# A change to a kernel

A Trainium2 kernel in raw Bass. Each change is traced through the code before it is run; then its result is given, and at the end why.

## The inputs

From the reference program:

~~~python
kernel_name = 'mk_perceiver_d1_seqx_r2_18a80c'
~~~

The reference program's inputs, by name, type and shape:

~~~text
x: float32 [4, 128, 512]
ctx_768: float32 [4, 2048, 384]
L0_xattn_Wq: float32 [512, 512]
L0_xattn_bq: float32 [512]
L0_xattn_Wk: float32 [384, 512]
L0_xattn_bk: float32 [512]
L0_xattn_Wv: float32 [384, 512]
L0_xattn_bv: float32 [512]
L0_attn_W_dq: float32 [512, 128]
L0_attn_W_uq: float32 [128, 512]
L0_attn_q_ln_g: float32 [128]
L0_attn_q_ln_b: float32 [128]
L0_attn_W_dkv: float32 [512, 128]
L0_attn_W_ukv: float32 [128, 1024]
L0_attn_kv_ln_g: float32 [128]
L0_attn_kv_ln_b: float32 [128]
L0_attn_W_o: float32 [512, 512]
L0_ffn_gate_w: float32 [16, 512]
L0_ffn_bias_e: float32 [16]
L0_ffn_up_w: float32 [16, 256, 512]
L0_ffn_down_w: float32 [16, 512, 256]
L0_ffn_shared_up: float32 [1024, 512]
L0_ffn_shared_down: float32 [512, 1024]
~~~

## The kernel

This version passes the check below. Parts that the changes do not touch are left out, as marked.

~~~python
from contextlib import ExitStack
import numpy as np
import concourse.bass as bass
from concourse import mybir
P = 128
# ... lines 6 to 11 stand in the diff
SHARED_BLOCKS = 4
def layer_program(nc, x, ctx_in, wq, wkT, wv, wd, wu, woT, experts, bq, bk, bv, gate, bias_e,
                  gammas_betas, out):
    NB, S, D = x.shape
    NKEY, TD = ctx_in.shape[1:]
    DC = D // P
    TC = TD // P
    CHUNK = 512
    KT = CHUNK // P
    NCH = NKEY // CHUNK
    G = NB * NCH
    HEADS = 16
    DH = D // HEADS
    ROWS = P // DH
    HT = HEADS // ROWS
    NX = experts.shape[0]
    NE = gate.shape[2]
    NSH = NX - NE
    IC = 2
    HALF = DC * IC * P
# ... lines 32 to 37 stand in the diff
    NW = 5
    W_Q, W_K, W_V, W_D, W_O = range(NW)
    assert S == P and HALF == IC * D and NE == GROUPS * PER and wd.shape[2] == 2 * P
    assert NB == 4 and HT == 4 and ROWS == 4 and NCH == KT == 4 and NSH == SHARED_BLOCKS
    with ExitStack() as es:
        def sb(name, shape, dt=F32):
            return es.enter_context(nc.sbuf_tensor(name, shape, dt))
        def at(name, shape, offset, dt=F32):
            return nc.alloc_sbuf_tensor_at(name, shape, dt, offset=offset)
        def f32(ap):
            return ap.bitcast(F32)
        def sem(name):
            return es.enter_context(nc.semaphore(name))
        ident = sb("ident", [P, P])
        upper = sb("upper", [P, P])
# ... lines 53 to 58 stand in the diff
        bv_s = sb("bv_s", [P, D])
        gate_s = sb("gate_s", [P, DC, NE])
# ... lines 61 to 63 left out
        gb_s = sb("gb_s", [P, 2, 2])
        res = sb("res", [P, NB, D])
# ... lines 66 to 79 stand in the diff
        var = sb("var", [P, 3 * NB])
        rstd = sb("rstd", [P, 3 * NB])
# ... lines 82 to 103 left out
        aT_first = DW[:, 2 * HALF + 2 * TD:3 * HALF + 2 * TD].rearrange("p (i t) -> p i t", i=2)
        masked = sb("masked", [P, HT * P], U8)
# ... lines 106 to 111 stand in the diff
        ring_at = start
        ct_at = ring_at + RING_B
        qk_at = ct_at + CT_B
        s_at = qk_at + QK_B
        wt_at = s_at + S_B
        ring = at("ring", [P, RING, KT, TD], ring_at)
# ... lines 118 to 120 left out
        sc = at("sc", [P, 2, NKEY], s_at)
        wT = at("wT", [P, 2, CHUNK], wt_at)
# ... lines 123 to 139 stand in the diff
        r_sc = at("r_sc", [P, NB, NE], qk_at + 768)
        r_pair = at("r_pair", [P, NB * GROUPS, 6], qk_at + 1024)
# ... lines 142 to 145 left out
        r_gm = at("r_gm", [P, NB, GROUPS], qk_at + 2304)
        r_msk = at("r_msk", [P, NB, NE], qk_at + 2432)
# ... lines 148 to 162 stand in the diff
        var_ok, rstd_ok, xn_ok, xT_mm, xhi_ok, xlo_ok = (sem(n) for n in ("var_ok", "rstd_ok", "xn_ok", "xT_mm", "xhi_ok", "xlo_ok"))
        small_ok, wu_in = sem("small_ok"), sem("wu_in")
        bv_ok = sem("bv_ok")
        q_mm, qhi_ok, qlo_ok, qk_mm, qkhi_ok, qklo_ok, c_mm, c_ok = (sem(n) for n in (
            "q_mm", "qhi_ok", "qlo_ok", "qk_mm", "qkhi_ok", "qklo_ok", "c_mm", "c_ok"))
        cT_mm, cThi_ok, cTlo_ok, s_mm, s_ok, xnb_ok, w_ok, wT_mm, wT_ok, o_mm, o_ok = (sem(n) for n in (
            "cT_mm", "cThi_ok", "cTlo_ok", "s_mm", "s_ok", "xnb_ok", "w_ok", "wT_mm", "wT_ok", "o_mm", "o_ok"))
        oT_mm, oThi_ok, oTlo_ok, att_mm, down_mm, var2_ok, rstd2_ok, cqn_ok, cqT_mm, cf_ok = (sem(n) for n in (
# ... lines 171 to 185 stand in the diff
        POST = NCH - 1 + LAG + 1
        U_STEP = POST + 4
# ... lines 188 to 190 left out
        B_S, B_W, B_O, B_POST, B_A = 2, 3, 4, 5, 7
        B_ACC, B_UP = (1, B_O, B_A, B_S), ((B_POST, 0), (6, B_W))
        def rows_bank(b):
            return 1 if b < NB // 2 else B_S
        FIRST = 2
        HT_TOK = T // 2
# ... lines 197 to 202 stand in the diff
            return slice(h * HT_TOK, (h + 1) * HT_TOK)
        def t_bank(g, t):
# ... lines 205 to 213 left out
        order = sorted([(POST + 1 + NCH * b, "middle", b) for b in range(NB)] +
                       [(WO_STEP + 1 + NCH * b, "last", b) for b in range(NB)])
        norm_no = {(kind, b): NB + i for i, (_, kind, b) in enumerate(order)}
        block = es.enter_context(nc.Block())
        @block.sync
        def _(sp):
# ... lines 220 to 248 left out
            sp.wait_ge(q_mm, DC)
            sp.dma_start(wu_s[:], wu[:, :, :].rearrange("p c n -> p (c n)")).then_inc(wu_in, 16)
            sp.wait_ge(w_lo, LO_V)
# ... lines 252 to 282 stand in the diff
            nc.gpsimd.memset(ident[:], 0.0).then_inc(pool_link, 1)
            nc.gpsimd.memset(upper[:], 0.0).then_inc(pool_link, 1)
# ... lines 285 to 290 stand in the diff
            nc.gpsimd.affine_select(out=upper[:], in_=upper[:], compare_op=ALU.is_ge, fill=1.0, base=0,
                                    pattern=[[-1, P]], channel_multiplier=1).then_inc(consts, 1)
# ... lines 293 to 298 stand in the diff
            for n in range(NB):
                inverse_root(n)
            pool.wait_ge(w_hi, W_Q + 1)
            nc.gpsimd.tensor_tensor(wq_l[:, 0:HALF], raw[:, 0, 0:HALF], f32(wq_h[:, 0:HALF]), ALU.subtract).then_inc(w_lo_pool, 1)
# ... lines 303 to 307 left out
            for step in range(1, STEPS):
# ... lines 309 to 313 left out
                if (u := unit_at(step, 1)) is not None:
                    b, r = divmod(u, ROWS)
                    pool.wait_ge(hrd_ok, u + 1)
                    w3 = hw[:, u % 2, :].rearrange("p (j k) -> p j k", j=HT)
# ... lines 318 to 335 stand in the diff
            def chunk_hi(g, t):
                act_e.wait_ge(cT_mm, TC * g + t + 1)
# ... lines 338 to 349 stand in the diff
                act_e.wait_ge(up_mm, k)
                nc.scalar.activation(a, bank[half_bank(e, h)][:].rearrange("p (m t) -> p m t", m=IC), ACT.Relu).then_inc(relu_ok, 1)
                act_e.wait_ge(relu_ok, k)
                nc.scalar.activation(a, a, ACT.Square).then_inc(sq_ok, 1)
# ... lines 354 to 371 left out
            for step in range(1, STEPS):
# ... lines 373 to 403 left out
                if (b := batch_at(step, POST + 3)) is not None:
                    for i in (1, 0):
                        act_e.wait_ge(qkv_mm, 3 * b + 2 - i)
                        nc.scalar.activation(qk_s[:, i, :], bank[(B_S, B_POST)[i]][:], ACT.Identity,
                                             scale=(HSCALE, 1.0)[i]).then_inc(qkv_ok, 1)
                if (b := batch_at(step, WO_STEP + 1)) is not None:
                    rows_hi(norm_no["last", b], b, bank[rows_bank(b)])
                if step == G + 1:
                    act_e.wait_ge(s_mm, G)
                    item_hi(W_O, wo_w[:, 0, :], DC * D)
                for e in range(FIRST):
# ... lines 415 to 423 stand in the diff
                    if u >= 2:
                        act_e.wait_ge(hwT_mm, u - 1)
# ... lines 426 to 440 left out
                if (b := batch_at(step, POST + 3)) is not None:
                    act_e.wait_ge(qkv_mm, 3 * b + 3)
                    copy(v_s[:, b % 2, :], bank[B_S][:]).then_inc(qkv_ok, 1)
                if (b := batch_at(step, NCH)) is not None:
                    chunk_weights(b, 0)
# ... lines 446 to 471 stand in the diff
            links = [0]
            def link(ins):
                links[0] += 1
                ins.then_inc(dve_link, 1)
                dve.wait_ge(dve_link, links[0])
# ... lines 477 to 488 stand in the diff
                V_.tensor_scalar(var[:, n:n + 1], mv[:, n, 1:2], EPS, None, ALU.add).then_inc(var_ok, 1)
# ... lines 490 to 495 stand in the diff
            def rows_lo(n, b, src):
                dve.wait_ge(xhi_ok, n + 1)
                V_.tensor_tensor(xT_l[:, :, tok(b)], src[:, :].rearrange("p (c t) -> p c t", c=DC),
                                 f32(xT_h[:, :, tok(b)]), ALU.subtract).then_inc(xlo_ok, 1)
# ... lines 500 to 509 left out
            def inverse_sums(u):
# ... lines 511 to 528 stand in the diff
                dve.wait_ge(sq_ok, k)
                V_.tensor_copy(gh[:, e, :, half(h)], a).then_inc(ghi_ok, 1)
                dve.wait_ge(ghi_ok, k)
                V_.tensor_tensor(gl[:, e, :, half(h)], a, f32(gh[:, e, :, half(h)]), ALU.subtract).then_inc(g_ok, 1)
            def flat(t):
                return t[:].rearrange("p b e -> p (b e)")
            def ranks(dst, c1, c2, v, n):
                mine = v[:].unsqueeze(3).to_broadcast([P, NB, n, n])
                other = v[:].unsqueeze(2).to_broadcast([P, NB, n, n])
                V_.tensor_tensor(c1[:], other, mine, ALU.is_gt)
                link(V_.tensor_tensor(c2[:], other, mine, ALU.is_equal))
                link(V_.tensor_tensor(c2[:], c2[:], earlier[:, 0:n, 0:n].unsqueeze(1).to_broadcast([P, NB, n, n]), ALU.mult))
                link(V_.tensor_tensor(c1[:], c1[:], c2[:], ALU.add))
                link(V_.tensor_reduce(out=dst[:], in_=c1[:], op=ALU.add, axis=AX.X))
            def routing():
                dve.wait_ge(rexp_ok, NB)
                link(V_.tensor_scalar(flat(r_one), flat(r_exp), 1.0, None, ALU.add))
                link(V_.reciprocal(flat(r_sco), flat(r_one)))
                link(V_.tensor_tensor(r_sc[:], r_sco[:], bias_s[:].unsqueeze(1).to_broadcast([P, NB, NE]), ALU.add))
                v = r_sc[:].rearrange("p b (g e) -> p (b g) e", g=GROUPS)
                V_.tensor_tensor(r_pair[:, :, 0:3], v[:, :, 0:3], v[:, :, 1:4], ALU.add)
                V_.tensor_tensor(r_pair[:, :, 3:5], v[:, :, 0:2], v[:, :, 2:4], ALU.add)
                link(V_.tensor_tensor(r_pair[:, :, 5:6], v[:, :, 0:1], v[:, :, 3:4], ALU.add))
                link(V_.tensor_reduce(out=flat(r_gs), in_=r_pair[:], op=ALU.max, axis=AX.X))
                ranks(r_gr, r_g1, r_g2, r_gs, GROUPS)
# ... lines 554 to 567 stand in the diff
            for b in range(NB):
# ... lines 569 to 596 left out
            for step in range(1, STEPS):
# ... lines 598 to 681 left out
                for e in range(FIRST):
# ... lines 683 to 725 stand in the diff
            def split_mm(dst, a, b, start, stop):
                mm(dst, a[0], b[1], start=start, stop=False)
                mm(dst, a[0], b[0], start=False, stop=False)
                return mm(dst, a[1], b[0], start=False, stop=stop)
# ... lines 730 to 737 left out
            def chunk_T(g, t):
                if t == 0:
                    pe.wait_ge(ctx_at[g % RING], 16 * (g // RING + 1))
                before = [TC * g_ + t_ for g_ in range(g + 1) for t_ in range(TC)
# ... lines 742 to 770 left out
            for b in range(NB):
                for c in range(DC):
# ... lines 773 to 803 stand in the diff
                    o = c * IC * P + m * P
                    last = split_mm(bank[half_bank(e, h)][:, m * HT_TOK:(m + 1) * HT_TOK],
# ... lines 806 to 809 left out
            def first_experts(step):
                for e in range(FIRST):
# ... lines 812 to 819 left out
                    for b in range(2):
                        if step == DOWN_STEP[e][b]:
                            pe.wait_ge(d_lo, e + 1)
# ... lines 823 to 829 stand in the diff
                b, r = divmod(u, ROWS)
                rows = slice(r * DH, (r + 1) * DH)
                pe.wait_ge(qkv_ok, 3 * b + 2)
                before = [v for v in range(u) if hs_bank(v) == hs_bank(u)]
# ... lines 834 to 991 left out
            pe.wait_ge(rexp_ok, NB)
# ... lines 993 to 1023 stand in the diff
    a = {k: np.asarray(v) for k, v in inputs.items()}
    D = a["x"].shape[2]
# ... lines 1026 to 1028 left out
    inner = up_w.shape[1]
# ... lines 1030 to 1061 left out
~~~

## The check

Each version is built for the chip and then run in the instruction-level simulator with its race detector on. The run must end, and the outputs must be finite and agree with the reference within bounds. A version can fail by a data race, a semaphore race, a deadlock, NaN or inf, wrong values, a read of memory that it has not written, or a refusal by the build. The simulator fills memory that was never written with NaN and refuses most reads of bytes that still belong to an earlier tile.

## Change 1, to the kernel above

~~~diff
--- before.py
+++ after.py
@@ -6,6 +6,7 @@
 F32 = mybir.dt.float32
 F32R = mybir.dt.float32r
 U8 = mybir.dt.uint8
+I32 = mybir.dt.int32
 ALU = mybir.AluOpType
 ACT = mybir.ActivationFunctionType
 AX = mybir.AxisListType
@@ -32,6 +33,8 @@
     T = NB * S
     GROUPS, PER, TOP_GROUPS, TOP_K, ROUTED_SCALE = 4, 4, 2, 4, 2.5
     EPS = 1e-5
+    NS = (T * TOP_K + NE * (P - 1)) // P
+    NK = TOP_K * NB
     XSCALE = float(D) ** -0.5
     HSCALE = float(DH) ** -0.5
     RING = 7
@@ -53,6 +56,14 @@
         lowest = sb("lowest", [P, 1])
         mhalf = sb("mhalf", [P, 2])
         earlier = sb("earlier", [P, NE, NE])
+        ones = sb("ones", [P, P])
+        row_no = sb("row_no", [P, P])
+        slot_no = sb("slot_no", [P, NS])
+        slot_row = sb("slot_row", [P, NS])
+        filled = sb("filled", [P, TOP_K])
+        place_no = sb("place_no", [P, TOP_K])
+        entry_no = sb("entry_no", [P, TOP_K, NB])
+        spare_row = sb("spare_row", [P, 1])
         bq_s = sb("bq_s", [P, DC])
         bk_s = sb("bk_s", [P, DC])
         bk2 = sb("bk2", [P, DC, 2], F32R)
@@ -66,14 +77,19 @@
         xn = sb("xn", [P, 2, D])
         xT_h = sb("xT_h", [P, DC, T], F32R)
         xT_l = sb("xT_l", [P, DC, T], F32R)
+        raw_at = -(-nc.sbuf_base // 32) * 32
         raw = sb("raw", [P, 2, 2 * HALF])
         uw_at = -(-nc.sbuf_base // 32) * 32
         sb("uw_space", [P, 4 * HALF])
         UW = at("UW", [P, 4 * HALF], uw_at, F32R)
+        dw_at = -(-nc.sbuf_base // 32) * 32
         DW = sb("DW", [P, 4 * HALF], F32R)
+        wv_at = -(-nc.sbuf_base // 32) * 32
         wv_w = sb("wv_w", [P, 2, TC * D], F32R)
+        qk_s_at = -(-nc.sbuf_base // 32) * 32
         qk_s = sb("qk_s", [P, 2, D])
         v_s = sb("v_s", [P, 2, D])
+        hw_at = -(-nc.sbuf_base // 32) * 32
         hw = sb("hw", [P, 2, HEADS // ROWS * P])
         stats = sb("stats", [P, 3 * NB, 6])
         mv = sb("mv", [P, 3 * NB, 2])
@@ -106,6 +122,12 @@
         wd_h, wd_l = DW[:, 0:HALF], DW[:, HALF:2 * HALF]
         u_w = [[UW[:, (2 * p + i) * HALF:(2 * p + i + 1) * HALF] for i in range(2)] for p in range(2)]
         d_w = [[DW[:, (2 * p + i) * HALF:(2 * p + i + 1) * HALF] for i in range(2)] for p in range(2)]
+        def u_part(e, i):
+            return u_w[e][i] if e < 2 else uw2[:, e - 2, i, :]
+        def d_part(e, i):
+            return d_w[e][i] if e < 2 else dw2[:, e - 2, i, :]
+        def inner(first, second, e, m):
+            return (first if e < 2 else second)[:, e % 2, m, :]
         start = -(-nc.sbuf_base // 32) * 32
         RING_B, CT_B, QK_B, S_B, WT_B = RING * KT * TD * 4, 4 * TC * CHUNK * 4, 2 * TC * T * 4, 2 * NKEY * 4, 2 * CHUNK * 4
         sb("arena", [P, (RING_B + CT_B + QK_B + S_B + WT_B) // 4])
@@ -123,17 +145,28 @@
         qT_h = at("qT_h", [P, DC, T], s_at, F32R)
         qT_l = at("qT_l", [P, DC, T], s_at + DC * T * 4, F32R)
         wo_w = at("wo_w", [P, 2, DC * D], ct_at, F32R)
-        hwT_last = at("hwT_last", [P, 2, HT * P], ring_at)
-        aT_last = at("aT_last", [P, 2, HT * P], ring_at + 4096, F32R)
+        hwT_last = at("hwT_last", [P, 2, HT * P], wt_at)
+        aT_last = at("aT_last", [P, 2, HT * P], qk_at + 8192, F32R)
         def hwT(u):
             return (hwT_first if u < NB * ROWS // 2 else hwT_last)[:, u % 2, :]
         def aT(b, i):
             return (aT_first if b < NB // 2 else aT_last)[:, i, :]
-        cwb = at("cwb", [P, NE, T], ring_at)
+        uw2 = at("uw2", [P, 2, 2, HALF], ring_at, F32R)
+        dw2 = at("dw2", [P, 2, 2, HALF], ring_at + 16384, F32R)
         act = at("act", [P, 2, IC, T], ring_at + 32768)
+        act2 = at("act2", [P, 2, IC, T], ct_at)
         gh = at("gh", [P, 2, IC, T], ct_at + 2 * DC * D * 4, F32R)
+        gh2 = at("gh2", [P, 2, IC, T], ct_at + DC * D * 4, F32R)
         gl = at("gl", [P, 2, IC, T], s_at + NB * D * 4, F32R)
-        y = at("y", [P, NB, D], s_at)
+        gl2 = at("gl2", [P, 2, IC, T], qk_s_at, F32R)
+        NXS, NWS, NYS = 5, 4, 3
+        xs = at("xs", [P, NXS, D], raw_at)
+        xsT = at("xsT", [P, 2, D], raw_at + NXS * D * 4)
+        ys = at("ys", [P, NYS, D], ct_at)
+        ws = [at(f"ws{i}", [P, 2 * HALF], (uw_at, uw_at + 8 * HALF, dw_at, dw_at + 8 * HALF)[i]) for i in range(NWS)]
+        hs = at("hs", [P, 2, IC * P], hw_at)
+        hsT = at("hsT", [P, 2, IC * P], hw_at + 2 * IC * P * 4)
+        yr = at("yr", [P, NB, TOP_K, D], ring_at)
         r_exp = at("r_exp", [P, NB, NE], qk_at)
         r_one = at("r_one", [P, NB, NE], qk_at + 256)
         r_sco = at("r_sco", [P, NB, NE], qk_at + 512)
@@ -148,15 +181,40 @@
         r_w = at("r_w", [P, NB, NE], qk_at + 2688)
         r_sum = at("r_sum", [P, NB], qk_at + 2944)
         cw = at("cw", [P, NB, NE], qk_at + 2976)
-        cwT = at("cwT", [NE, T], qk_at + 3232)
+        r_rank = at("r_rank", [P, NB, NE], qk_at + 3232)
+        r_sel = at("r_sel", [P, NB, NE], qk_at + 3488)
+        r_pos = at("r_pos", [P, NB, NE], qk_at + 3744)
+        r_nt4 = at("r_nt4", [P, NE, TOP_K], qk_at + 4000)
+        r_nt = at("r_nt", [P, NE], qk_at + 4256)
+        r_base = at("r_base", [P, NE], qk_at + 4320)
+        r_end = at("r_end", [P, NE], qk_at + 4384)
+        r_is = at("r_is", [P, TOP_K, NB * NE], qk_at + 4448)
+        r_at = at("r_at", [P, TOP_K, NB * NE], qk_at + 5472)
+        pos4 = at("pos4", [P, NK], qk_at + 6496)
+        pos_int = at("pos_int", [P, NK], qk_at + 7840, I32)
+        row_int = at("row_int", [P, NK], qk_at + 7776, I32)
+        cw4 = at("cw4", [P, NK], qk_at + 6560)
+        row4 = at("row4", [P, NK], qk_at + 6624)
+        slot4 = at("slot4", [P, NK], qk_at + 6688)
+        s_exp = at("s_exp", [P, NS], qk_at + 6752)
+        s_ent = at("s_ent", [P, NS], qk_at + 6880)
+        s_cw = at("s_cw", [P, NS], qk_at + 7008)
+        s_free = at("s_free", [P, NS], qk_at + 7136)
+        slot_expert = at("slot_expert", [P, NS], qk_at + 7264, I32)
+        s_int = at("s_int", [P, NS], qk_at + 7392, I32)
+        from_row = at("from_row", [P, NS], qk_at + 7520, I32)
+        to_row = at("to_row", [P, NS], qk_at + 7648, I32)
+        in_row = at("in_row", [P, NK, P], wv_at)
+        in_slot = at("in_slot", [P, NK, 2 * NS], wv_at + NK * P * 4)
         r_c1 = at("r_c1", [P, NB, NE, NE], s_at)
         r_c2 = at("r_c2", [P, NB, NE, NE], s_at + 4096)
-        cw_dram = nc.dram_tensor("cw_dram", (NE, T), F32, kind="Internal").ap()
+        x_rows = nc.dram_tensor("x_rows", (T, D), F32, kind="Internal").ap()
+        y_rows = nc.dram_tensor("y_rows", (T * TOP_K + P, D), F32, kind="Internal").ap()
         bank = [es.enter_context(nc.psum_tensor(f"bank{i}", [P, 512], F32)) for i in range(8)]
         x_in, small_in = [sem(f"x_in{b}") for b in range(NB)], sem("small_in")
         raw_in = [sem("raw_in0"), sem("raw_in1")]
         ctx_at = [sem(f"ctx_in{i}") for i in range(RING)]
-        consts = sem("consts")
+        consts, numbers = sem("consts"), sem("numbers")
         w_hi, w_lo, w_lo_pool = sem("w_hi"), sem("w_lo"), sem("w_lo_pool")
         LO_Q, LO_V, LO_D, LO_O = 1, 2, 3, 4
         u_hi, u_lo, d_hi, d_lo = sem("u_hi"), sem("u_lo"), sem("d_hi"), sem("d_lo")
@@ -171,15 +229,20 @@
             "oT_mm", "oThi_ok", "oTlo_ok", "att_mm", "down_mm", "var2_ok", "rstd2_ok", "cqn_ok", "cqT_mm", "cf_ok"))
         qkv_mm, qkv_ok, hs_mm, hnb_ok, exp_ok, hrd_ok, hw_ok, hwT_mm, hwT_ok, a_mm, ahi_ok, alo_ok, wo_mm, x2_ok = (sem(n) for n in (
             "qkv_mm", "qkv_ok", "hs_mm", "hnb_ok", "exp_ok", "hrd_ok", "hw_ok", "hwT_mm", "hwT_ok", "a_mm", "ahi_ok", "alo_ok", "wo_mm", "x2_ok"))
-        lg_mm, rexp_ok, cw_ok, cwT_mm, cwT_ok, cw_out = (sem(n) for n in ("lg_mm", "rexp_ok", "cw_ok", "cwT_mm", "cwT_ok", "cw_out"))
-        CW_PARTS = (0, 2, 4, 8, NE)
-        cwb_in = [sem(f"cwb_in{i}") for i in range(len(CW_PARTS) - 1)]
-        up_mm, relu_ok, sq_ok, g_ok, acc_mm, y_mm, y_ok, y_out = (sem(n) for n in (
-            "up_mm", "relu_ok", "sq_ok", "g_ok", "acc_mm", "y_mm", "y_ok", "y_out"))
+        lg_mm, rexp_ok, sel_ok, cnt_mm, cnt_ok, ent_ok, ent_mm, idx_ok = (sem(n) for n in (
+            "lg_mm", "rexp_ok", "sel_ok", "cnt_mm", "cnt_ok", "ent_ok", "ent_mm", "idx_ok"))
+        up_mm, relu_ok, sq_ok, g_ok, acc_mm, base_ok, y_ok, y_out = (sem(n) for n in (
+            "up_mm", "relu_ok", "sq_ok", "g_ok", "acc_mm", "base_ok", "y_ok", "y_out"))
+        rows_out = [sem(f"rows_out{b}") for b in range(NB)]
+        xs_in = [sem(f"xs_in{i}") for i in range(NXS)]
+        ws_in = [sem(f"ws_in{i}") for i in range(NWS)]
+        ys_out = [sem(f"ys_out{i}") for i in range(NYS)]
+        yr_in = [sem(f"yr_in{b}") for b in range(NB)]
+        xsT_mm, xsT_ok, hs_up, hs_ok, hsT_mm, hsT_ok, ys_mm, ys_ok = (sem(n) for n in (
+            "xsT_mm", "xsT_ok", "hs_up", "hs_ok", "hsT_mm", "hsT_ok", "ys_mm", "ys_ok"))
         dve_link, pool_link = sem("dve_link"), sem("pool_link")
         IN_SLOT = (3, 2)
         NSMALL = 7
-        PAIRS = (NX - 2 - NSH) // 2
         def tok(b):
             return slice(b * S, (b + 1) * S)
         LAG = 5
@@ -197,6 +260,7 @@
         UP_SPLIT, DOWN_SPLIT = (25, 26), (28, 30)
         UP_STEP = ((26, 27), (28, 28))
         DOWN_STEP = ((30, 31), (31, 32))
+        B_XT, B_H, B_HT, B_Y = (0, B_POST), (6, B_W), (1, B_O), (B_A, B_S)
         def half_bank(e, h):
             return B_UP[e][0] if h else B_POST
         def half(h):
@@ -252,31 +316,34 @@
             load_item(W_O, woT, DC * D)
             for g in range(RING, G):
                 load_chunk(g)
-            def load_expert(e, parity):
-                sp.dma_start(raw[:, parity, :], experts[bass.ds(e, 1)].rearrange("e p n -> p (e n)")).then_inc(raw_in[parity], 16)
+            def load_expert(e):
+                sp.dma_start(raw[:, e % 2, :], experts[e]).then_inc(raw_in[e % 2], 16)
             sp.wait_ge(w_lo, LO_O)
-            load_expert(0, 0)
-            load_expert(1, 1)
-            def load_next(e, parity):
+            load_expert(0)
+            load_expert(1)
+            for e in range(FIRST):
                 sp.wait_ge(u_lo, e + 1)
                 sp.wait_ge(d_lo, e + 1)
-                load_expert(e + 2, parity)
-            for e in range(NSH - 1):
-                load_next(e, e % 2)
-            sp.wait_ge(cwT_ok, 1)
-            sp.dma_start(cw_dram, cwT[:, :]).then_inc(cw_out, 16)
-            sp.wait_ge(cw_out, 16)
-            for i in range(len(CW_PARTS) - 1):
-                part = slice(CW_PARTS[i], CW_PARTS[i + 1])
-                sp.dma_start(cwb[:, part, :], cw_dram[part, :].partition_broadcast(P)).then_inc(cwb_in[i], 16)
-                if i == 1:
-                    load_next(NSH - 1, 1)
-            with sp.Fori(0, PAIRS) as i:
-                for p in range(2):
-                    load_next(i * 2 + NSH + p, p)
+                load_expert(e + FIRST)
+            sp.wait_ge(idx_ok, 1)
+            for s in range(NS):
+                e = sp.value_load(slot_expert[0:1, s:s + 1], min_val=NSH, max_val=NX - 1)
+                if s < 2:
+                    sp.wait_ge(up_mm, 2 * FIRST)
+                elif s < NWS:
+                    sp.wait_ge(acc_mm, FIRST)
+                else:
+                    sp.wait_ge(ys_mm, s - NWS + 1)
+                sp.dma_start(ws[s % NWS][:], experts[bass.ds(e, 1)].rearrange("e p n -> p (e n)")).then_inc(ws_in[s % NWS], 16)
+            for i in range(NYS):
+                sp.wait_ge(ys_out[i], 16 * len(range(i, NS, NYS)))
+            sp.wait_ge(acc_mm, NSH)
+            for b in range(NB):
+                o = b * P * TOP_K
+                sp.dma_start(yr[:, b], y_rows[o:o + P * TOP_K, :].rearrange("(p k) d -> p k d", k=TOP_K)).then_inc(yr_in[b], 16)
             for b in range(NB):
                 sp.wait_ge(y_ok, b + 1)
-                sp.dma_start(out[b], y[:, b, :]).then_inc(y_out, 16)
+                sp.dma_start(out[b], res[:, b, :]).then_inc(y_out, 16)
             sp.wait_ge(y_out, 16 * NB)
         @block.gpsimd
         def _(pool):
@@ -285,6 +352,7 @@
             nc.gpsimd.memset(earlier[:], 1.0).then_inc(pool_link, 1)
             nc.gpsimd.memset(lowest[:], -3.4e38).then_inc(consts, 1)
             nc.gpsimd.memset(mhalf[:], -0.5).then_inc(consts, 1)
+            nc.gpsimd.memset(ones[:], 1.0)
             pool.wait_ge(pool_link, 3)
             nc.gpsimd.affine_select(out=ident[:], in_=ident[:], compare_op=ALU.not_equal, fill=1.0, base=0,
                                     pattern=[[-1, P]], channel_multiplier=1).then_inc(consts, 1)
@@ -293,6 +361,15 @@
             nc.gpsimd.affine_select(out=earlier[:], in_=earlier[:], compare_op=ALU.is_gt, fill=0.0, base=0,
                                     pattern=[[1, NE], [-1, NE]], channel_multiplier=0).then_inc(consts, 1)
             pool.wait_ge(consts, 5)
+            nc.gpsimd.iota(row_no[:], [[1, P]], base=0, channel_multiplier=0, allow_small_or_imprecise_dtypes=True)
+            nc.gpsimd.iota(slot_no[:], [[1, NS]], base=0, channel_multiplier=0, allow_small_or_imprecise_dtypes=True)
+            nc.gpsimd.iota(slot_row[:], [[P, NS]], base=0, channel_multiplier=0, allow_small_or_imprecise_dtypes=True)
+            nc.gpsimd.iota(filled[:], [[P, TOP_K]], base=0, channel_multiplier=0, allow_small_or_imprecise_dtypes=True)
+            nc.gpsimd.iota(place_no[:], [[1, TOP_K]], base=0, channel_multiplier=0, allow_small_or_imprecise_dtypes=True)
+            nc.gpsimd.iota(entry_no[:], [[1, TOP_K], [TOP_K * P, NB]], base=1, channel_multiplier=TOP_K,
+                           allow_small_or_imprecise_dtypes=True)
+            nc.gpsimd.iota(spare_row[:], [[0, 1]], base=T * TOP_K + 1, channel_multiplier=1,
+                           allow_small_or_imprecise_dtypes=True).then_inc(numbers, 1)
             def inverse_root(n):
                 pool.wait_ge(var_ok, n + 1)
                 nc.gpsimd.tensor_tensor(rstd[:, n:n + 1], var[:, n:n + 1], mhalf[:, 0:1], ALU.pow).then_inc(rstd_ok, 1)
@@ -318,18 +395,44 @@
                     rd = hrd[:, b, r * HT:(r + 1) * HT].unsqueeze(2).to_broadcast([P, HT, P])
                     nc.gpsimd.tensor_tensor(w3, w3, rd, ALU.mult).then_inc(hw_ok, 1)
                 if (b := batch_at(step, WO_STEP)) is not None:
-                    inverse_root(norm_no["last", b])
+                    n = norm_no["last", b]
+                    inverse_root(n)
+                    pool.wait_ge(xn_ok, n + 1)
+                    nc.gpsimd.dma_start(x_rows[tok(b), :], xn[:, n % 2, :]).then_inc(rows_out[b], 16)
+            def gather_rows(s):
+                if s >= NXS:
+                    pool.wait_ge(xsT_mm, s - NXS + 1)
+                nc.gpsimd.indirect_dma_start(
+                    out=xs[:, s % NXS, :], out_offset=None, in_=x_rows,
+                    in_offset=bass.IndirectOffsetOnAxis(ap=from_row[:, s:s + 1], axis=0),
+                ).then_inc(xs_in[s % NXS], 16)
+            def scatter_rows(s):
+                pool.wait_ge(ys_ok, s + 1)
+                nc.gpsimd.indirect_dma_start(
+                    out=y_rows, out_offset=bass.IndirectOffsetOnAxis(ap=to_row[:, s:s + 1], axis=0),
+                    in_=ys[:, s % NYS, :], in_offset=None,
+                ).then_inc(ys_out[s % NYS], 16)
+            for b in range(NB):
+                pool.wait_ge(rows_out[b], 16)
+            pool.wait_ge(idx_ok, 1)
+            pool.wait_ge(d_lo, NSH)
+            for s in range(NXS):
+                gather_rows(s)
+            for s in range(NS):
+                scatter_rows(s)
+                if s + NXS < NS:
+                    gather_rows(s + NXS)
         @block.scalar
         def _(act_e):
             copy = nc.scalar.copy
             def item_hi(n, dst, cols):
                 act_e.wait_ge(raw_in[n % 2], 16 * (n // 2 + 1))
                 copy(dst, raw[:, n % 2, 0:cols]).then_inc(w_hi, 1)
-            def up_hi(pair, p):
-                act_e.wait_ge(raw_in[p], (pair + IN_SLOT[p] + 1) * 16)
-                copy(u_w[p][0], raw[:, p, 0:HALF]).then_inc(u_hi, 1)
-            def down_hi(e, p):
-                copy(d_w[p][0], raw[:, p, HALF:2 * HALF]).then_inc(d_hi, 1)
+            def up_hi(e):
+                act_e.wait_ge(raw_in[e % 2], (e // 2 + IN_SLOT[e % 2] + 1) * 16)
+                copy(u_part(e, 0), raw[:, e % 2, 0:HALF]).then_inc(u_hi, 1)
+            def down_hi(e):
+                copy(d_part(e, 0), raw[:, e % 2, HALF:2 * HALF]).then_inc(d_hi, 1)
             def rows_hi(n, b, src):
                 act_e.wait_ge(xT_mm, n + 1)
                 copy(xT_h[:, :, tok(b)], src[:, :].rearrange("p (c t) -> p c t", c=DC)).then_inc(xhi_ok, 1)
@@ -338,12 +441,13 @@
                 if g >= 2 and t == 0:
                     act_e.wait_ge(s_mm, g - 1)
                 copy(cT[:, g % 2, 0, t, :], bank[t_bank(g, t)][:]).then_inc(cThi_ok, 1)
-            def squares(e, p):
+            def squares(e):
                 for m in range(IC):
+                    a = inner(act, act2, e, m)
                     act_e.wait_ge(up_mm, IC * e + m + 1)
-                    nc.scalar.activation(act[:, p, m, :], bank[B_UP[p][m]][:], ACT.Relu).then_inc(relu_ok, 1)
+                    nc.scalar.activation(a, bank[B_UP[e % 2][m]][:], ACT.Relu).then_inc(relu_ok, 1)
                     act_e.wait_ge(relu_ok, IC * e + m + 1)
-                    nc.scalar.activation(act[:, p, m, :], act[:, p, m, :], ACT.Square).then_inc(sq_ok, 1)
+                    nc.scalar.activation(a, a, ACT.Square).then_inc(sq_ok, 1)
             def squares_half(e, h):
                 k = FIRST * h + e + 1
                 a = act[:, e, :, half(h)]
@@ -415,9 +519,9 @@
                     if step == UP_STEP[e][1] + 1:
                         squares_half(e, 0)
                     if step == UP_SPLIT[e]:
-                        up_hi(0, e)
+                        up_hi(e)
                     if step == DOWN_SPLIT[e]:
-                        down_hi(e, e)
+                        down_hi(e)
                 if (u := unit_at(step, 0)) is not None:
                     b, r = divmod(u, ROWS)
                     act_e.wait_ge(hnb_ok, u + 1)
@@ -446,26 +550,29 @@
                 if (b := batch_at(step, WO_STEP + 2)) is not None:
                     act_e.wait_ge(lg_mm, b + 1)
                     nc.scalar.activation(r_exp[:, b, :], bank[rows_bank(b)][:, 0:NE], ACT.Exp, scale=-1.0).then_inc(rexp_ok, 1)
-            for e in range(NSH):
-                if e < FIRST:
-                    squares_half(e, 1)
-                else:
-                    squares(e, e % 2)
-                up_hi(e // 2 + 1, e % 2)
-                if e >= 1:
-                    act_e.wait_ge(acc_mm, e)
-                    down_hi(e + 1, (e + 1) % 2)
-            with act_e.Fori(0, PAIRS) as i:
-                for p in range(2):
-                    e = i * 2 + NSH + p
-                    squares(e, p)
-                    up_hi(i + NSH // 2 + 1, p)
-                    act_e.wait_ge(acc_mm, e)
-                    down_hi(e + 1, 1 - p)
-            squares(NX - 2, 0)
-            act_e.wait_ge(acc_mm, NX - 2)
-            down_hi(NX - 1, 1)
-            squares(NX - 1, 1)
+            for e in range(FIRST):
+                squares_half(e, 1)
+                up_hi(e + FIRST)
+                down_hi(e + FIRST)
+            for e in range(FIRST, NSH):
+                squares(e)
+            def slot_hidden_T(s):
+                act_e.wait_ge(hsT_mm, s + 1)
+                if s >= 2:
+                    act_e.wait_ge(ys_mm, s - 1)
+                nc.scalar.activation(hsT[:, s % 2, :], bank[B_HT[s % 2]][:, 0:IC * P], ACT.Square).then_inc(hsT_ok, 1)
+            def slot_results(s):
+                act_e.wait_ge(ys_mm, s + 1)
+                if s >= NYS:
+                    act_e.wait_ge(ys_out[s % NYS], 16 * (s // NYS))
+                nc.scalar.activation(ys[:, s % NYS, :], bank[B_Y[s % 2]][:], ACT.Identity,
+                                     scale=s_cw[:, s:s + 1]).then_inc(ys_ok, 1)
+            act_e.wait_ge(idx_ok, 1)
+            for s in range(NS + 2):
+                if 1 <= s <= NS:
+                    slot_hidden_T(s - 1)
+                if s >= 2:
+                    slot_results(s - 2)
         @block.vector
         def _(dve):
             V_ = nc.vector
@@ -477,12 +584,12 @@
             def item_lo(n, hi, lo, cols):
                 dve.wait_ge(w_hi, n + 1)
                 V_.tensor_tensor(lo, raw[:, n % 2, 0:cols], f32(hi), ALU.subtract).then_inc(w_lo, 1)
-            def up_lo(e, p):
+            def up_lo(e):
                 dve.wait_ge(u_hi, e + 1)
-                V_.tensor_tensor(u_w[p][1], raw[:, p, 0:HALF], f32(u_w[p][0]), ALU.subtract).then_inc(u_lo, 1)
-            def down_lo(e, p):
+                V_.tensor_tensor(u_part(e, 1), raw[:, e % 2, 0:HALF], f32(u_part(e, 0)), ALU.subtract).then_inc(u_lo, 1)
+            def down_lo(e):
                 dve.wait_ge(d_hi, e + 1)
-                V_.tensor_tensor(d_w[p][1], raw[:, p, HALF:2 * HALF], f32(d_w[p][0]), ALU.subtract).then_inc(d_lo, 1)
+                V_.tensor_tensor(d_part(e, 1), raw[:, e % 2, HALF:2 * HALF], f32(d_part(e, 0)), ALU.subtract).then_inc(d_lo, 1)
             def moments(n, b):
                 link(V_.bn_stats(stats[:, n, :], res[:, b, :]))
                 link(V_.bn_aggr(mv[:, n, :], stats[:, n, :]))
@@ -490,6 +597,9 @@
             def normalise(n, b):
                 if n >= 2:
                     dve.wait_ge(xT_mm, n - 1)
+                    kind, before = order[n - 2 - NB][1:] if n - 2 >= NB else ("first", 0)
+                    if kind == "last":
+                        dve.wait_ge(rows_out[before], 16)
                 dve.wait_ge(rstd_ok, n + 1)
                 V_.tensor_scalar(xn[:, n % 2, :], res[:, b, :], mv[:, n, 0:1], rstd[:, n:n + 1],
                                  ALU.subtract, ALU.mult).then_inc(xn_ok, 1)
@@ -511,18 +621,15 @@
                 b, r = divmod(u, ROWS)
                 dve.wait_ge(exp_ok, u + 1)
                 V_.reciprocal(hrd[:, b, r * HT:(r + 1) * HT], hden[:, b, r * HT:(r + 1) * HT]).then_inc(hrd_ok, 1)
-            weighted, ghi_ok = sem("weighted"), sem("ghi_ok")
-            def gated(e, p, routed):
+            ghi_ok = sem("ghi_ok")
+            def gated(e):
                 for m in range(IC):
                     k = IC * e + m + 1
                     dve.wait_ge(sq_ok, k)
-                    a = act[:, p, m, :]
-                    if routed:
-                        V_.tensor_tensor(a, a, cwb[:, bass.ds(e - NSH, 1), :].rearrange("p e t -> p (e t)"), ALU.mult).then_inc(weighted, 1)
-                        dve.wait_ge(weighted, k - IC * NSH)
-                    V_.tensor_copy(gh[:, p, m, :], a).then_inc(ghi_ok, 1)
+                    a, hi = inner(act, act2, e, m), inner(gh, gh2, e, m)
+                    V_.tensor_copy(hi, a).then_inc(ghi_ok, 1)
                     dve.wait_ge(ghi_ok, k)
-                    V_.tensor_tensor(gl[:, p, m, :], a, f32(gh[:, p, m, :]), ALU.subtract).then_inc(g_ok, 1)
+                    V_.tensor_tensor(inner(gl, gl2, e, m), a, f32(hi), ALU.subtract).then_inc(g_ok, 1)
             def gated_half(e, h):
                 k = FIRST * h + e + 1
                 a = act[:, e, :, half(h)]
@@ -554,14 +661,63 @@
                 link(V_.tensor_scalar(flat(r_gm), flat(r_gr), float(TOP_GROUPS), None, ALU.is_lt))
                 link(V_.tensor_tensor(r_msk[:].rearrange("p b (g e) -> p (b g) e", g=GROUPS), v,
                                       flat(r_gm).unsqueeze(2).to_broadcast([P, NB * GROUPS, PER]), ALU.mult))
-                ranks(r_w, r_c1, r_c2, r_msk, NE)
-                link(V_.scalar_tensor_tensor(out=flat(r_w), in0=flat(r_w), scalar=float(TOP_K), in1=flat(r_sco),
-                                             op0=ALU.is_lt, op1=ALU.mult))
+                ranks(r_rank, r_c1, r_c2, r_msk, NE)
+                V_.tensor_scalar(flat(r_sel), flat(r_rank), float(TOP_K), None, ALU.is_lt).then_inc(sel_ok, 1)
+                dve.wait_ge(sel_ok, 1)
+                link(V_.tensor_tensor(flat(r_w), flat(r_sel), flat(r_sco), ALU.mult))
                 link(V_.tensor_reduce(out=r_sum[:], in_=r_w[:], op=ALU.add, axis=AX.X))
                 link(V_.tensor_scalar(r_sum[:], r_sum[:], 1e-20, None, ALU.add))
                 link(V_.reciprocal(r_sum[:], r_sum[:]))
-                V_.scalar_tensor_tensor(out=cw[:], in0=r_w[:], scalar=ROUTED_SCALE, in1=r_sum[:].unsqueeze(2).to_broadcast([P, NB, NE]),
-                                        op0=ALU.mult, op1=ALU.mult).then_inc(cw_ok, 1)
+                link(V_.scalar_tensor_tensor(out=cw[:], in0=r_w[:], scalar=ROUTED_SCALE, in1=r_sum[:].unsqueeze(2).to_broadcast([P, NB, NE]),
+                                             op0=ALU.mult, op1=ALU.mult))
+            def by_place(dst, values):
+                link(V_.tensor_tensor(r_at[:], r_is[:], flat(values).unsqueeze(1).to_broadcast([P, TOP_K, NB * NE]), ALU.mult))
+                link(V_.tensor_reduce(out=dst[:], in_=r_at[:].rearrange("p k (b e) -> p (k b) e", b=NB), op=ALU.add, axis=AX.X))
+            def slots():
+                counts = bank[B_A][:, NB * NE:NB * NE + NE]
+                dve.wait_ge(cnt_mm, 1)
+                dve.wait_ge(numbers, 1)
+                link(V_.tensor_tensor(r_nt4[:], counts.unsqueeze(2).to_broadcast([P, NE, TOP_K]),
+                                      filled[:].unsqueeze(1).to_broadcast([P, NE, TOP_K]), ALU.is_gt))
+                link(V_.tensor_reduce(out=r_nt[:], in_=r_nt4[:], op=ALU.add, axis=AX.X))
+                t16 = r_c1[:, 0]
+                link(V_.tensor_tensor(t16, r_nt[:].unsqueeze(1).to_broadcast([P, NE, NE]), earlier[:], ALU.mult))
+                link(V_.tensor_reduce(out=r_base[:], in_=t16, op=ALU.add, axis=AX.X))
+                V_.scalar_tensor_tensor(out=r_pos[:], in0=r_base[:].unsqueeze(1).to_broadcast([P, NB, NE]), scalar=float(P),
+                                        in1=bank[B_A][:, 0:NB * NE].rearrange("p (b e) -> p b e", b=NB),
+                                        op0=ALU.mult, op1=ALU.add).then_inc(cnt_ok, 1)
+                dve.wait_ge(cnt_ok, 1)
+                link(V_.tensor_tensor(r_is[:], flat(r_rank).unsqueeze(1).to_broadcast([P, TOP_K, NB * NE]),
+                                      place_no[:].unsqueeze(2).to_broadcast([P, TOP_K, NB * NE]), ALU.is_equal))
+                by_place(pos4, r_pos)
+                by_place(cw4, cw)
+                link(V_.tensor_copy(pos_int[:], pos4[:]))
+                link(V_.tensor_scalar(row_int[:], pos_int[:], P - 1, None, ALU.bitwise_and))
+                link(V_.tensor_copy(row4[:], row_int[:]))
+                link(V_.tensor_tensor(slot4[:], pos4[:], row4[:], ALU.subtract))
+                V_.tensor_tensor(in_row[:], row_no[:].unsqueeze(1).to_broadcast([P, NK, P]),
+                                 row4[:].unsqueeze(2).to_broadcast([P, NK, P]), ALU.is_equal)
+                eq = r_c2[:].rearrange("p b e f -> p (b e f)")[:, 0:NK * NS].rearrange("p (q s) -> p q s", q=NK)
+                link(V_.tensor_tensor(eq, slot_row[:].unsqueeze(1).to_broadcast([P, NK, NS]),
+                                      slot4[:].unsqueeze(2).to_broadcast([P, NK, NS]), ALU.is_equal))
+                V_.tensor_tensor(in_slot[:, :, 0:NS], eq, entry_no[:].rearrange("p k b -> p (k b)").unsqueeze(2).to_broadcast([P, NK, NS]), ALU.mult)
+                V_.tensor_tensor(in_slot[:, :, NS:2 * NS], eq, cw4[:].unsqueeze(2).to_broadcast([P, NK, NS]), ALU.mult).then_inc(ent_ok, 1)
+            def slot_experts():
+                link(V_.tensor_tensor(r_end[:], r_base[:], r_nt[:], ALU.add))
+                ended = r_c1[:].rearrange("p b e f -> p (b e f)")[:, 0:NS * NE].rearrange("p (s e) -> p s e", s=NS)
+                link(V_.tensor_tensor(ended, slot_no[:].unsqueeze(2).to_broadcast([P, NS, NE]),
+                                      r_end[:].unsqueeze(1).to_broadcast([P, NS, NE]), ALU.is_ge))
+                link(V_.tensor_reduce(out=s_exp[:], in_=ended, op=ALU.add, axis=AX.X))
+                link(V_.tensor_scalar(slot_expert[:], s_exp[:], float(NE - 1), float(NSH), ALU.min, ALU.add))
+            def slot_entries():
+                dve.wait_ge(ent_mm, 1)
+                V_.tensor_copy(s_cw[:], bank[B_POST][:, NS:2 * NS])
+                link(V_.tensor_copy(s_ent[:], bank[B_POST][:, 0:NS]))
+                V_.tensor_scalar(s_int[:], s_ent[:], 1.0, 0.0, ALU.subtract, ALU.max)
+                link(V_.tensor_scalar(s_free[:], s_ent[:], 0.0, spare_row[:, 0:1], ALU.is_equal, ALU.mult))
+                V_.tensor_scalar(from_row[:], s_int[:], 2, None, ALU.logical_shift_right)
+                V_.scalar_tensor_tensor(out=to_row[:], in0=s_ent[:], scalar=1.0, in1=s_free[:],
+                                        op0=ALU.subtract, op1=ALU.add).then_inc(idx_ok, 1)
             for b in range(NB):
                 dve.wait_ge(x_in[b], 16)
                 moments(b, b)
@@ -683,43 +839,45 @@
                     if step == UP_STEP[e][1] + 2:
                         gated_half(e, 0)
                     if step == UP_SPLIT[e]:
-                        up_lo(e, e)
+                        up_lo(e)
                     if step == DOWN_SPLIT[e]:
-                        down_lo(e, e)
+                        down_lo(e)
+            for e in range(FIRST):
+                up_lo(e + FIRST)
+                down_lo(e + FIRST)
+            routing()
             for e in range(FIRST):
                 gated_half(e, 1)
-                up_lo(e + 2, e)
-            down_lo(FIRST, 0)
-            routing()
-            for e in range(FIRST, NSH):
-                dve.wait_ge(acc_mm, e - 1)
-                gated(e, e % 2, False)
-                if e == FIRST:
-                    dve.wait_ge(cwT_mm, 1)
-                    V_.tensor_copy(cwT[:, :], bank[B_UP[0][0]][0:NE, :]).then_inc(cwT_ok, 1)
-                up_lo(e + 2, e % 2)
-                down_lo(e + 1, (e + 1) % 2)
-            def routed_pair(i):
-                for p in range(2):
-                    e = i * 2 + NSH + p
-                    dve.wait_ge(acc_mm, e - 1)
-                    gated(e, p, True)
-                    up_lo(e + 2, p)
-                    down_lo(e + 1, 1 - p)
-            dve.wait_ge(cwb_in[0], 16)
-            routed_pair(0)
-            for i in range(1, len(CW_PARTS) - 1):
-                dve.wait_ge(cwb_in[i], 16)
-            with dve.Fori(1, PAIRS) as i:
-                routed_pair(i)
-            dve.wait_ge(acc_mm, NX - 3)
-            gated(NX - 2, 0, True)
-            down_lo(NX - 1, 1)
-            dve.wait_ge(acc_mm, NX - 2)
-            gated(NX - 1, 1, True)
+            slots()
+            gated(FIRST)
+            slot_experts()
+            slot_entries()
+            gated(FIRST + 1)
+            def slot_rows(s):
+                dve.wait_ge(xsT_mm, s + 1)
+                if s >= 2:
+                    dve.wait_ge(hs_up, s - 1)
+                V_.tensor_copy(xsT[:, s % 2, :], bank[B_XT[s % 2]][:]).then_inc(xsT_ok, 1)
+            def slot_hidden(s):
+                dve.wait_ge(hs_up, s + 1)
+                if s >= 2:
+                    dve.wait_ge(hsT_mm, s - 1)
+                V_.tensor_scalar(hs[:, s % 2, :], bank[B_H[s % 2]][:, 0:IC * P], 0.0, None, ALU.max).then_inc(hs_ok, 1)
+            slot_rows(0)
+            dve.wait_ge(acc_mm, NSH)
             for b in range(NB):
-                dve.wait_ge(y_mm, b + 1)
-                V_.tensor_tensor(y[:, b, :], bank[B_ACC[b]][:], res[:, b, :], ALU.add).then_inc(y_ok, 1)
+                V_.tensor_tensor(res[:, b, :], bank[B_ACC[b]][:], res[:, b, :], ALU.add).then_inc(base_ok, 1)
+            for s in range(NS):
+                slot_hidden(s)
+                if s + 1 < NS:
+                    slot_rows(s + 1)
+            for b in range(NB):
+                dve.wait_ge(yr_in[b], 16)
+                for k in range(TOP_K):
+                    last = V_.tensor_tensor(res[:, b, :], res[:, b, :], yr[:, b, k, :], ALU.add)
+                    if k < TOP_K - 1:
+                        link(last)
+                last.then_inc(y_ok, 1)
         @block.tensor
         def _(pe):
             mm = nc.tensor.matmul
@@ -773,31 +931,26 @@
                     mm(bank[3][:, 2 * b:2 * b + 2], qT_h[:, c, tok(b)], bk2[:, c, :], start=c == 0, stop=False)
                     last = mm(bank[3][:, 2 * b:2 * b + 2], qT_l[:, c, tok(b)], bk2[:, c, :], start=False, stop=c == DC - 1)
             last.then_inc(c_mm, 1)
-            def up(e, p, read=True):
+            def up(e):
                 pe.wait_ge(u_lo, e + 1)
                 for m in range(IC):
-                    if read:
-                        pe.wait_ge(relu_ok, IC * (e - 2) + m + 1)
                     for c in range(DC):
                         o = c * IC * P + m * P
-                        last = split_mm(bank[B_UP[p][m]][:], (u_w[p][0][:, o:o + P], u_w[p][1][:, o:o + P]),
+                        last = split_mm(bank[B_UP[e % 2][m]][:], (u_part(e, 0)[:, o:o + P], u_part(e, 1)[:, o:o + P]),
                                         (xT_h[:, c, :], xT_l[:, c, :]), c == 0, c == DC - 1)
                     last.then_inc(up_mm, 1)
-            def down_tile(e, p, b, first=False, final=False):
+            def down_tile(e, b, first=False, final=False):
                 for m in range(IC):
                     o = m * D
-                    last = split_mm(bank[B_ACC[b]][:], (gh[:, p, m, tok(b)], gl[:, p, m, tok(b)]),
-                                    (d_w[p][0][:, o:o + D], d_w[p][1][:, o:o + D]), first and m == 0, final and m == IC - 1)
+                    last = split_mm(bank[B_ACC[b]][:], (inner(gh, gh2, e, m)[:, tok(b)], inner(gl, gl2, e, m)[:, tok(b)]),
+                                    (d_part(e, 0)[:, o:o + D], d_part(e, 1)[:, o:o + D]), first and m == 0, final and m == IC - 1)
                 return last
-            def down(e, p, final=False):
+            def down(e, final=False):
                 pe.wait_ge(d_lo, e + 1)
                 pe.wait_ge(g_ok, IC * (e + 1))
                 for b in range(NB):
-                    last = down_tile(e, p, b, final=final)
-                    if final:
-                        last.then_inc(y_mm, 1)
-                if not final:
-                    last.then_inc(acc_mm, 1)
+                    last = down_tile(e, b, final=final)
+                last.then_inc(acc_mm, 1)
             def up_half(e, h, m):
                 pe.wait_ge(u_lo, e + 1)
                 for c in range(DC):
@@ -823,7 +976,7 @@
                             pe.wait_ge(g_ok, e + 1)
                             if e == 0:
                                 pe.wait_ge(rexp_ok, 2)
-                            down_tile(e, e, b, first=e == 0)
+                            down_tile(e, b, first=e == 0)
             def early(u):
                 return u % ROWS != 0 and u >= ROWS + 2
             def unit_scores(u):
@@ -993,31 +1146,84 @@
             def down_half(e):
                 pe.wait_ge(g_ok, FIRST + e + 1)
                 for b in (2, 3):
-                    last = down_tile(e, e, b, first=e == 0)
+                    last = down_tile(e, b, first=e == 0)
                 last.then_inc(acc_mm, 1)
+            def counts():
+                pe.wait_ge(sel_ok, 1)
+                pe.wait_ge(alo_ok, NB)
+                sel = r_sel[:].rearrange("p b e -> p (b e)")
+                mm(bank[B_A][:, 0:NB * NE], upper[:], sel, start=True, stop=False)
+                for j in range(1, NB):
+                    mm(bank[B_A][:, j * NE:NB * NE], ones[:], sel[:, 0:(NB - j) * NE], start=False, stop=j == NB - 1)
+                for b in range(NB):
+                    last = mm(bank[B_A][:, NB * NE:(NB + 1) * NE], ones[:], sel[:, b * NE:(b + 1) * NE], start=b == 0, stop=b == NB - 1)
+                last.then_inc(cnt_mm, 1)
+            def entries():
+                pe.wait_ge(ent_ok, 1)
+                pe.wait_ge(relu_ok, IC * FIRST + 1)
+                for q in range(NK):
+                    last = mm(bank[B_POST][:, 0:2 * NS], in_row[:, q, :], in_slot[:, q, :], start=q == 0, stop=q == NK - 1)
+                last.then_inc(ent_mm, 1)
+            pe.wait_ge(relu_ok, FIRST + 1)
+            up(2)
+            counts()
+            pe.wait_ge(relu_ok, FIRST + 2)
+            up(3)
+            pe.wait_ge(cnt_ok, 1)
             down_half(0)
-            pe.wait_ge(relu_ok, FIRST + 1)
-            up(2, 0, read=False)
             down_half(1)
-            pe.wait_ge(relu_ok, FIRST + 2)
-            up(3, 1, read=False)
-            pe.wait_ge(cw_ok, 1)
-            pe.wait_ge(relu_ok, IC * 2 + 1)
-            for b in range(NB):
-                last = nc.tensor.transpose(bank[B_UP[0][0]][0:NE, tok(b)], cw[:, b, :], ident[:])
-            last.then_inc(cwT_mm, 1)
-            down(2, 0)
-            pe.wait_ge(cwT_ok, 1)
-            up(4, 0)
-            down(3, 1)
-            with pe.Fori(0, PAIRS) as i:
-                for p in range(2):
-                    e = i * 2 + NSH + p
-                    up(e + 1, 1 - p)
-                    down(e, p)
-            up(NX - 1, 1)
-            down(NX - 2, 0)
-            down(NX - 1, 1, final=True)
+            down(2)
+            entries()
+            down(3, final=True)
+            def slot_rows_T(s):
+                pe.wait_ge(xs_in[s % NXS], 16 * (s // NXS + 1))
+                if s == 0:
+                    pe.wait_ge(relu_ok, IC * FIRST + 2)
+                elif s == 1:
+                    pe.wait_ge(idx_ok, 1)
+                else:
+                    pe.wait_ge(xsT_ok, s - 1)
+                for c in range(DC):
+                    last = nc.tensor.transpose(bank[B_XT[s % 2]][:, c * P:(c + 1) * P], xs[:, s % NXS, c * P:(c + 1) * P], ident[:])
+                last.then_inc(xsT_mm, 1)
+            def slot_up(s):
+                pe.wait_ge(xsT_ok, s + 1)
+                pe.wait_ge(ws_in[s % NWS], 16 * (s // NWS + 1))
+                if s < 2:
+                    pe.wait_ge(relu_ok, IC * NSH)
+                else:
+                    pe.wait_ge(hs_ok, s - 1)
+                for c in range(DC):
+                    last = mm(bank[B_H[s % 2]][:, 0:IC * P], xsT[:, s % 2, c * P:(c + 1) * P],
+                              ws[s % NWS][:, c * IC * P:(c + 1) * IC * P], start=c == 0, stop=c == DC - 1)
+                last.then_inc(hs_up, 1)
+            def slot_hidden_T(s):
+                pe.wait_ge(hs_ok, s + 1)
+                if s < 2:
+                    pe.wait_ge(base_ok, NB)
+                else:
+                    pe.wait_ge(hsT_ok, s - 1)
+                for m in range(IC):
+                    last = nc.tensor.transpose(bank[B_HT[s % 2]][:, m * P:(m + 1) * P], hs[:, s % 2, m * P:(m + 1) * P], ident[:])
+                last.then_inc(hsT_mm, 1)
+            def slot_down(s):
+                pe.wait_ge(hsT_ok, s + 1)
+                if s >= 2:
+                    pe.wait_ge(ys_ok, s - 1)
+                for m in range(IC):
+                    last = mm(bank[B_Y[s % 2]][:], hsT[:, s % 2, m * P:(m + 1) * P],
+                              ws[s % NWS][:, HALF + m * D:HALF + (m + 1) * D], start=m == 0, stop=m == IC - 1)
+                last.then_inc(ys_mm, 1)
+            slot_rows_T(0)
+            for s in range(NS + 2):
+                if s < NS:
+                    slot_up(s)
+                if 1 <= s <= NS:
+                    slot_hidden_T(s - 1)
+                if s + 1 < NS:
+                    slot_rows_T(s + 1)
+                if s >= 2:
+                    slot_down(s - 2)
 def kernel(**inputs):
     import concourse.bacc as bacc
     from concourse.bass_utils import run_bass_kernel_spmd
~~~

### Trace

1. Hunks in order.
   - Constants: NS=(2048+16·127)//128=31, NK=16. New tables (`ones`, iota rows), and `*_at` addresses recorded for later overlays.
   - `u_part`/`d_part`/`inner` choose second buffers for experts 2 and 3. `hwT_last` moves to wt_at and `aT_last` to qk_at+8192.
   - New overlays: uw2/dw2/yr (ring), act2/ys/gh2 (ct), gl2 (qk_s+v_s), xs/xsT (raw), ws (UW, DW), hs/hsT (hw), in_row/in_slot (wv), index tables (qk).
   - DRAM x_rows and y_rows replace cw_dram. New semaphores.
   - SP: four static expert loads, 31 loads by `value_load`, then yr and out.
   - Pool: iotas, row stores, gathers, scatters.
   - ACT and DVE: shared experts, slot tables, slot pipeline.
   - PE: counts, entries, slot loop on bank pairs (0,5), (6,3), (1,4), (7,2).

2. Sizes. D=512 gives DC=4 and, with IC=2, HALF=IC·D=1024. Bytes per partition:
   - in_row 16·128·4=8192 plus in_slot 16·62·4=3968 makes 12160. wv_w is 4096·TC, so TC≥3 is needed.
   - `act` ends at ring+40960. The ring is 112·TD, which is 43008 at TC=3.
   - aT_last ends at qk+12288, and QK_B is 4096·TC=12288. gh ends at ct+24576, and CT_B is 8192·TC=24576.
   - ws pairs: 2·8192 each inside UW and DW (16384). xs 10240+xsT 4096=14336, inside raw 16384. hs+hsT=4096=hw. gl2 8192=qk_s+v_s.
   - Index tables run without overlap from 0 to pos_int's end at 7904, below 8192.
   TC≥3 makes everything fit. TD is the last dimension of `ctx_768`, 384, so TC=3. New named tensors add about 1.4 KiB; the full total cannot be formed from the printed lines.

3. Do the moved attention buffers meet live readers? aT_last overlays qk. The scores read qk at steps near 16, while units of batch 2 come after POST+3+8=20. hwT_last overlays wT, whose last PE readers precede unit 8's transpose if the omitted PE lines follow those step numbers. MATMULs complete in program order, as the Trainium skill's TensorE page states, and a writer of hwT must wait for that transpose. The exact lines are left out; no printed line contradicts this.

4. Shared experts, semaphores. The halves bring up_mm, relu_ok, sq_ok and g_ok to 4. up(2) makes up_mm 5,6 on banks 5,0; up(3) makes 7,8 on banks 6,3. PE first takes `relu_ok, FIRST + 1`=3, which frees bank 5 after expert 0's second half, and then 4 for bank 6. raw_in for e=2 is (1+3+1)·16=80: three items plus two experts on parity 0. For e=3, (1+2+1)·16=64 also matches.
   Is the `acc_mm` wait removed before the gated() calls missed? gh2, gl2 and act2 are separate from the first pair's buffers, so nothing is reused. up_hi(2) writes the ring after ACT has waited for up_mm 3, behind all ring reads on PE.

5. Cycle check. DVE runs up_lo/down_lo(2,3), routing (sel_ok), gated_half twice, then slots waiting `cnt_mm`. PE runs up(2), counts (sel_ok), up(3), then waits `cnt_ok`. DVE needs sq_ok 3 and 4 before slots, and ACT gives those. Then gated(2) gives g_ok 6, down(2) and entries follow, and ent_mm frees slot_entries. gated(3) gives g_ok 8 for down(3). No cycle.

6. Bank reuse. counts writes bank 7 after sel_ok and alo_ok; cnt_ok is awaited before down_half writes banks 7 and 2. The counts group's second start clears bits of a finished sum, not its data. entries writes bank 5 after relu_ok 5, the relu that reads `B_UP[0][0]`=5. Slot 0 transposes into bank 0 after relu 6, slot 1 into bank 5 after idx_ok. slot_up's banks 6,3 follow relu 8. Banks 1,4 follow base_ok 4, and banks 7,2 follow through hsT_ok. No two engines remain on one bank.

7. Index arithmetic. `upper` is 1 where p<j, so the first matmul gives an exclusive prefix; the j loop adds earlier batches. Example: expert count 130 gives 130>0 and 130>128, so 2 tiles. Base sums lower-numbered experts through `earlier`. Position 130 splits into row 2 and slot offset 128, matching slot_row 128·1. entry_no=1+4p+512b+k, so (entry-1)>>2=128b+p: the token. An empty place has s_ent=0, from_row 0, cw 0, and to_row 0-1+2049+p=2048+p, inside T·4+128 rows. At most 31 tiles can arise (4080/128), and unused slots clamp to expert NX-1. Every y_rows row below 2048 is written once.

8. Weights into ws. ws0/1 wait `up_mm, 2 * FIRST`=4, the last read of UW by experts 0 and 1. ws2/3 wait acc_mm 2, after down_half(1). Slot 4 waits ys_mm 1, that is slot_down(0) at PE iteration 2, before slot_up(4). Slot 30 waits ys_mm 27, issued at iteration 28. Experts 2 and 3 read uw2/dw2, not UW/DW, so no overlap. The register-offset load form was already present.

9. Slot pipeline. Slot 5's gather follows scatter(0) and xsT_mm 1; scatter(0) needs ys_ok 1, from iteration 2, while slot_rows_T(5) runs at iteration 4. ys slot 0 is reused at s=3 after ys_out 16. hs, hsT and xsT each have a two-back wait: `hsT_mm, s - 1`, `ys_mm, s - 1`, `hs_up, s - 1`. At the end, iteration 32 does slot_down(30), and ACT's last pass does slot_results(30). Each DMA semaphore serves one slot, and its next DMA is gated through that slot's consumer, so no two fills are in flight on it.

10. Does the row store race with xn? Pool waits xn_ok n+1 before reading; normalise(n+2) waits rows_out of the "last" batch held there. Pool's wait needs rstd only up to n, which it has issued in number order, so no cycle. Gathers wait for all rows_out, and xs over raw waits d_lo 4, which follows the last raw reads. `ones` is memset before the affine selects that signal consts, and inverse_root results follow on the same queue long before counts.

11. Final sums. yr overlays uw2/dw2 after acc_mm 4 and all ys_out. res is written at base_ok and read again only after hsT_mm, which follows base_ok, so that read is ordered; the four adds are linked. y_rows row 512b+4p+k matches the yr rearrangement. A same-engine case remains: s_int is read by from_row after the linked s_free, one intervening waited instruction. That closes it.

12. Operand rules. Pool touches no PSUM. Each DVE instruction has at most one PSUM input (counts, prefix). Bit operations use int32. The slot matmuls are fp32 with at most 512 columns. The down layout HALF+m·D equals the old d half, and Square after the transpose of max(h,0) equals relu squared.

13. Weighing. No printed line leads to a fault. The riskiest access is the weight load into UW and DW over shared weights, closed by `sp.wait_ge(up_mm, 2 * FIRST)` and `sp.wait_ge(acc_mm, FIRST)`. The remaining doubts are the unformed space total and the omitted attention lines. The forecast is a pass.

Verdict before the run: it passes the check (chance of passing: 79 in 100).

### Result

The version failed with a data race.

~~~text
RaceCondition: Single-core race (core 0)
WRITE(y_rows) without proper synchronization with prior op WRITE(y_rows) that updates ys_out0 to 16, but this WRITE only waited on ys_out0 >= 0. Both are SDMA packets (numbered per (queue, engine) ring, over the whole run, in the order their producers registered them): prior is packet #9 on SWDGE queue 0 (qPoolDynamic) engine 8; current is packet #11 on SWDGE queue 0 (qPoolDynamic) engine 8: same ring (engine 8), but no packet from #9 up to (not including) #11 carries DMB or WB, and a bit on the later packet itself orders nothing before it. Remedy: DMB or WB on the earlier packet (or one betwe [cut]
Prior Instruction I-794 :  PL DMACopy out=[dt.float32@y_rows_set:[[512, 2176], [1, 512]]] in=[dt.float32@ys_76_set:[[1536, 128], [1, 512]], dt.int32@to_row_120_set:[[31, 128], [1, 1]], R[Pool_last_index_792]] queue=qPoolDynamic mode=Copy oob_is_err=True cce_op=AluOpType.bypass single_packet=False ant_dge_precooked=False  update:S[ys_out0]+=16
Current Instruction I-802 :  PL DMACopy out=[dt.float32@y_rows_set:[[512, 2176], [1, 512]]] in=[dt.float32@ys_76_set+512:[[1536, 128], [1, 512]], dt.int32@to_row_120_set+1:[[31, 128], [1, 1]], R[Pool_last_index_800]] queue=qPoolDynamic mode=Copy oob_is_err=True cce_op=AluOpType.bypass single_packet=False ant_dge_precooked=False  update:S[ys_out1]+=16
~~~

## Trying a fix

Both operations are Pool scatters into `y_rows`: prior I-794, packet #9, is slot 0 and raises `ys_out0` to 16; current I-802, packet #11, is slot 1 and waited only on `ys_out0 >= 0`. Both outputs name all 2176 rows. The message is cut inside its remedy. In the change's `scatter_rows`, only `ys_ok` is awaited, which shows that the source is ready, not that the previous write landed. One ring does not order two writes. Rows below 2048 are distinct, but 31 slots hold 3968 places for 2048 entries, and empty places share row 2048+p, so scatters really can overlap. Each scatter must await its predecessor's full count, 16·((s-1)//3+1) on `ys_out[(s-1)%3]`. Waiting in `scatter_rows` also covers every earlier scatter. Gathers only read `x_rows`; the row stores are disjoint.

~~~diff
--- before.py
+++ after.py
@@ -409,4 +409,6 @@
             def scatter_rows(s):
                 pool.wait_ge(ys_ok, s + 1)
+                if s >= 1:
+                    pool.wait_ge(ys_out[(s - 1) % NYS], 16 * ((s - 1) // NYS + 1))
                 nc.gpsimd.indirect_dma_start(
                     out=y_rows, out_offset=bass.IndirectOffsetOnAxis(ap=to_row[:, s:s + 1], axis=0),
~~~

By induction every earlier write has landed before the next scatter starts. The awaited DMA is always already issued, so the wait adds no cycle. The next increment of that semaphore comes from scatter s+2, after this wait on Pool, so no count is overtaken. No space is added. The remaining risk is a later fault in slot reuse, the final `yr` loads or the values, which the first message could have hidden; a pass is likely. Chance of passing: 84 in 100.

The patched version passed the check.

The run confirms that waiting for the preceding scatter's full `ys_out` count removes the race; the patched version was not run on a chip. The patch cures the fault but adds more order than needed: scatters whose rows are distinct lose their overlap too. Another place to mend is `spare_row` with the height of `y_rows`, giving each slot its own spare rows.

## Why change 1 failed

The deciding rule, that one ring does not order two writes unless a packet from the earlier one up to the later one carries a barrier bit, stands in the message; the Trainium skill's DMA page names the completion semaphore as the ordering that a kernel author has. Before the change there was no `y_rows` to scatter into: `cw_dram` was written by one DMA, and SP awaited `cw_out` before reading it. Only the checker objects: `yr` loads rows below 2048 alone, so whichever write lands last in a spare row is never read. For the outputs, then, the patch only quiets the check.

The trace in hindsight. Step 7 computed the shared row and passed over it: "to_row 0-1+2049+p=2048+p, inside T·4+128 rows" and "Every y_rows row below 2048 is written once". Bounds and the real rows were tested; whether two slots share a spare row was not. `spare_row` as `[P, 1]`, used for all NS columns, shows that they do.

Some overlap between slots fewer than three apart is certain for any routing. At p=127 at most 2048/128=16 of 31 slots are filled, so at least 15 are empty, and slots at least three apart number at most 11. The message names the whole tensor, not single rows.

Step 9 then closed the scatters by "no two fills are in flight on it". That holds for each semaphore and each `ys` slot, but the destination `y_rows` is common to all three `ys_out` semaphores, and step 9 never asked what the scatters write.

Step 13's "No printed line leads to a fault" falls with these. The arithmetic in step 7 is right; only the question of overlapping writes was missing.

To carry over. Where two DMAs that write one tensor can be in flight at once, compare their destinations, including the dummy rows that padding is sent to. A semaphore per source buffer does not by itself order writes from different buffers to a shared destination, and the race detector can object even to rows that nobody reads.
